# A change to a kernel

A Trainium2 kernel in raw Bass. Each change is traced through the code before it is run; then its result is given, and at the end why.

## The inputs

From the reference program:

~~~python
kernel_name = 'mk_hybrid_d1_jaxref_r4_d6ac92'
~~~

The reference program's inputs, by name, type and shape:

~~~text
L0_attn_a_x: float32 [8, 512, 256]
L0_attn_a_qk_w: float32 [256, 512]
L0_attn_a_qk_b: float32 [512]
L0_attn_a_lepe_w: float32 [3, 256, 256]
L0_attn_a_lepe_b: float32 [256]
L0_attn_b_ln1_w: float32 [256]
L0_attn_b_ln1_b: float32 [256]
L0_attn_b_ln2_w: float32 [256]
L0_attn_b_ln2_b: float32 [256]
L0_attn_b_time_decay: float32 [256]
L0_attn_b_time_first: float32 [256]
L0_attn_b_time_mix_k: float32 [1, 1, 256]
L0_attn_b_time_mix_v: float32 [1, 1, 256]
L0_attn_b_time_mix_r: float32 [1, 1, 256]
L0_attn_b_w_key: float32 [256, 256]
L0_attn_b_w_value: float32 [256, 256]
L0_attn_b_w_recept: float32 [256, 256]
L0_attn_b_w_output: float32 [256, 256]
L0_attn_b_f_time_mix_k: float32 [1, 1, 256]
L0_attn_b_f_time_mix_r: float32 [1, 1, 256]
L0_attn_b_f_w_key: float32 [256, 1024]
L0_attn_b_f_w_recept: float32 [256, 256]
L0_attn_b_f_w_value: float32 [1024, 256]
L0_ffn_gate_w: float32 [8, 256]
L0_ffn_w1: float32 [8, 256, 512]
L0_ffn_w2: float32 [8, 512, 256]
L0_ffn_w3: float32 [8, 256, 512]
~~~

## The kernel

This version passes the check below. Parts that the changes do not touch are left out, as marked.

~~~python
import concourse.bass as bass
from concourse import mybir
from contextlib import ExitStack
from dataclasses import dataclass, replace
F32 = mybir.dt.float32
F32R = mybir.dt.float32r
I32 = mybir.dt.int32
U32 = mybir.dt.uint32
ALU = mybir.AluOpType
ACT = mybir.ActivationFunctionType
AXX = mybir.AxisListType.X
P = 128
B, N, C = 8, 512, 256
TB = N // P
T = B * TB
KC = C // P
# ... lines 17 to 19 left out
HC = H // P
# ... lines 21 to 34 left out
PIECE = KC * H
PIECES = 6
F = 4 * C
FCH = F // P
# ... lines 39 to 68 left out
def wait_count(engine, sem, value):
    if isinstance(value, int) and value <= 0:
        return
    engine.wait_ge(sem, value)
def wait_apart(engine, sem, value, passed):
    wait_count(engine, sem, value)
    engine.sem_inc(passed, 1)
class OwnSteps:
    def __init__(self, engine, sem, per_round):
        self.engine, self.sem, self.per_round = engine, sem, per_round
        self.base, self.k = 0, 0
    def round(self, r):
        assert self.k in (0, self.per_round), (self.k, self.per_round)
        self.base, self.k = r * self.per_round, 0
    def link(self, ins, passed=None):
        self.k += 1
        ins.then_inc(self.sem, 1)
        self.engine.wait_ge(self.sem, self.base + self.k)
        if passed is not None:
            self.engine.sem_inc(passed, 1)
# ... lines 89 to 100 left out
        last = nc.vector.max(tp[:, j, :], lg[:, j, :])
    own.link(last, passed["dve"])
    for j in range(TB):
        last = nc.vector.max_index(ti[:, j, :], tp[:, j, :], lg[:, j, :])
# ... lines 105 to 111 left out
        last = nc.scalar.activation(ex[:, j, :], lg[:, j, :], ACT.Exp, bias=top[:, j:j + 1], accum_out=total[:, j:j + 1])
# ... lines 113 to 115 left out
        last = nc.scalar.activation(xg[:, j, C:RW], ex[:, j, :], ACT.Copy, scale=total[:, j:j + 1])
# ... lines 117 to 121 left out
class Shelf:
    def __init__(self, flat):
        self.flat, self.at = flat, 0
    def take(self, shape, dt=F32):
        width = 1
        for n in shape[1:]:
            width *= n
        part = self.flat[:, self.at:self.at + width]
        self.at += width
        if dt is not F32:
            part = part.bitcast(dt)
        if len(shape) == 3:
            return part.rearrange("p (a b) -> p a b", b=shape[2])
        if len(shape) == 4:
            return part.rearrange("p (a b c) -> p a b c", b=shape[2], c=shape[3])
        return part
# ... lines 138 to 140 left out
def overlaid(nc, tensors):
    with ExitStack() as ctx:
        return [ctx.enter_context(nc.sbuf_tensor(name, shape, dt)) for name, shape, dt in tensors]
# ... lines 144 to 157 left out
class Route:
    def __init__(self, hots, ranks, small, rounded, row_hot, block_hot, sent, bank, placed, late, by_pool, sem):
        self.late, self.by_pool = late, by_pool
        self.hot = Shelf(hots).take([P, TOPK, EX, T])
        s = Shelf(rounded)
        self.both_early, self.both_late = s.take([P, EX, TE]), [s.take([P, EX, hi - lo]) for lo, hi in late]
        self.spot, self.region = s.take([P, BW]), s.take([P, P])
        s = Shelf(ranks)
        self.earlier, self.rank, self.chosen = s.take([P, EX, TE]), s.take([P, EX, TE]), s.take([P, TOPK, EX, TE])
        s = Shelf(small)
        self.earlier_late, self.rank_late = ([s.take([P, EX, hi - lo]) for lo, hi in late] for _ in range(2))
        self.chosen_late = [s.take([P, TOPK, EX, hi - lo]) for lo, hi in late]
        self.lanef = s.take([P, TOPK, T])
        self.posf, self.posi = s.take([P, TOPK, T]), s.take([P, TOPK, T], I32)
        self.lane_at, self.block_at = s.take([P, TOPK, T], I32), s.take([P, TOPK, T], I32)
        self.counti = s.take([P, EX], I32)
        self.total, self.room, self.end, self.base, self.offset = (s.take([P, EX]) for _ in range(5))
        self.home, self.above, self.used, self.moved, self.scored = (s.take([P, EX]) for _ in range(5))
        self.dest, self.spare = s.take([P, 1]), s.take([P, BW])
        self.row_hot = [Shelf(f).take([P, TOPK, CH, P]) for f in row_hot]
        self.block_hot = [Shelf(f).take([P, TOPK, CH, RB]) for f in block_hot]
        self.sent = [Shelf(f).take([P, TOPK, CH, RB]) for f in sent]
        early_bank, late_bank, self.region_bank = bank
        cells = EX * TE
        self.before, self.all = early_bank[:, 0:cells], early_bank[:, cells:2 * cells]
        spans = [(2 * EX * (lo - TE), EX * (hi - lo)) for lo, hi in late]
        self.before_late = [late_bank[:, at:at + n] for at, n in spans]
        self.all_late = [late_bank[:, at + n:at + 2 * n] for at, n in spans]
        self.table = self.region_bank[:, P:P + BW]
        self.placed = placed
        self.own, self.both_ready, self.count_done = sem("r_own"), sem("r_both_ready"), sem("r_count_done")
        self.counts_read = sem("r_counts_read")
        self.block_hot_ready, self.row_hot_ready = sem("r_block_hot_ready"), sem("r_row_hot_ready")
        self.lanes_ready, self.pool_rows_ready = sem("r_lanes_ready"), sem("r_pool_rows_ready")
        self.sent_ready, self.sent_used = sem("r_sent_ready"), sem("r_sent_used")
        self.region_ready, self.spot_ready, self.table_done = sem("r_region_ready"), sem("r_spot_ready"), sem("r_table_done")
# ... lines 194 to 197 left out
    for part in r.earlier_late:
# ... lines 199 to 216 left out
    own.link(nc.vector.scalar_tensor_tensor(out=r.rank, in0=r.base.unsqueeze(2).to_broadcast([P, EX, TE]), scalar=float(P),
                                            in1=r.rank, op0=ALU.mult, op1=ALU.add))
# ... lines 219 to 268 left out
def send_tokens(nc, act, r, const, n):
# ... lines 270 to 273 left out
    for j in range(CH):
        t = n * CH + j
        last = nc.scalar.activation(r.sent[n % depth][:, :, j, :], r.block_hot[n % len(r.block_hot)][:, :, j, :], ACT.Copy,
                                    scale=const.token[:, t:t + 1])
# ... lines 278 to 308 left out
        own.link(nc.vector.scalar_tensor_tensor(out=r.offset, in0=r.base, scalar=float(P), in1=r.total, op0=ALU.mult, op1=ALU.add))
# ... lines 310 to 317 left out
    own.link(nc.vector.scalar_tensor_tensor(out=r.scored, in0=r.moved, scalar=1.0, in1=r.home, op0=ALU.mult, op1=ALU.mult,
                                            accum_out=r.dest))
# ... lines 320 to 342 left out
    both, before, everyone = (r.both_early, r.before, r.all) if n == 0 else (r.both_late[n - 1], r.before_late[n - 1], r.all_late[n - 1])
# ... lines 344 to 361 left out
def load_expert(sp, ring, w_split, n, piece, done):
    for half in range(2):
        part = slice(half * PIECE // 2, (half + 1) * PIECE // 2)
# ... lines 365 to 410 left out
def phase_attention(nc, x_dram, qk_w, qk_b, lepe_w, lepe_b, gate_s, cos_t, sin_t,
# ... lines 412 to 419 left out
    with ExitStack() as ctx:
        def sb(name, shape, dt=F32):
            return ctx.enter_context(nc.sbuf_tensor(name, shape, dt))
        def sem(name):
            sems.append(nc.alloc_semaphore(name))
            return sems[-1]
# ... lines 426 to 444 left out
        xn = [Shelf(f[:]).take([P, TB, C]) for f in xn_flat]
# ... lines 446 to 493 left out
        route = Route(lepe_flat[:], xn_flat[0][:], qk_flat[:], xnT_flat[2][:], [f[:] for f in (hi_flat, lo_flat, xnT_flat[0], *whi)],
                      [ex_flat[:, 0:2 * N], ex_flat[:, 2 * N:4 * N]] + [f[:].rearrange("p m n -> p (m n)") for f in (kB, kr, u, qr)], [f[:] for f in (lepe_hi_flat, lepe_lo_flat, xnT_flat[3], *wlo)],
                      (l1, q1, q0), placed, ((TE, T),), (1, 3), lambda name: sem("a_" + name))
# ... lines 497 to 508 left out
        def _(sp):
            xv = x_dram.rearrange("b (t p) c -> p (b t) c", p=P)
# ... lines 511 to 581 left out
        def _(act):
# ... lines 583 to 611 left out
            def normalise(dst, mvt, shifts, b, done):
                for j in range(TB):
                    last = nc.scalar.activation(dst[:, j, 0:C], tile_of(x, b, j), ACT.Identity, bias=shifts[:, j:j + 1],
                                                scale=mvt[:, j, 1:2])
# ... lines 616 to 900 left out
        def _(pe):
# ... lines 902 to 907 left out
            def gate_transposes(b):
                pe.wait_ge(xg_ready, b)
                transposes(xg, round_gate(b))
            def gate_products(b):
                pe.wait_ge(t_emptied, round_gate(b) + 1)
                for j in range(TB):
                    for k in range(KC):
                        last = nc.tensor.matmul(tb0[:, j * EX:(j + 1) * EX], xgT[:, k, j * P:(j + 1) * P], gate_s[:, k, :],
                                                start=(k == 0), stop=(k == KC - 1))
                last.then_inc(t_filled, 1)
# ... lines 918 to 1018 left out
def phase_experts(nc, tag, normed_dram, x_dram, stored, w_split, const, bank, passed, ring, first_in, placed, gathered, handed=None):
# ... lines 1020 to 1022 left out
    with ExitStack() as ctx:
        def sb(name, shape, dt=F32):
            return ctx.enter_context(nc.sbuf_tensor(tag + name, shape, dt))
        def sem(name):
            return ctx.enter_context(nc.semaphore(tag + name))
# ... lines 1028 to 1039 left out
        hT_hi, hT_lo = ([sb(f"hT_{part}{i}", [P, HC, P], F32R) for i in range(2)] for part in ("hi", "lo"))
# ... lines 1041 to 1050 left out
        silu_done, h_ready, hT_hi_ready, hT_ready, y_evac = (sem("silu_done"), sem("h_ready"), sem("hT_hi_ready"),
# ... lines 1052 to 1147 left out
        def _(dve):
# ... lines 1149 to 1166 left out
            def evacuate_x(i, par):
# ... lines 1168 to 1171 left out
                nc.vector.tensor_tensor(xT_lo[par][:], xt_bank[:, 0:C], xT_hi[par][:].bitcast(F32), ALU.subtract).then_inc(xT_ready, 1)
# ... lines 1173 to 1179 left out
            def low_h(i, par):
                dve.wait_ge(hT_hi_ready, i + 1)
                nc.vector.tensor_tensor(hT_lo[par][:].rearrange("p k t -> p (k t)"), th_bank[par][:],
                                        hT_hi[par][:].rearrange("p k t -> p (k t)").bitcast(F32), ALU.subtract).then_inc(hT_ready, 1)
            evacuate_x(0, 0)
            row_scores(0, 0)
            def step(i, q):
# ... lines 1187 to 1195 left out
                nc.vector.scalar_tensor_tensor(out=h[par][:], in0=g[par][:], scalar=score[par][:, 0:1], in1=b_bank[par][:],
                                               op0=ALU.mult, op1=ALU.mult).then_inc(h_ready, 1)
# ... lines 1198 to 1200 left out
        def _(pe):
            pe.sem_inc(y_done, 1)
# ... lines 1203 to 1222 left out
            def transpose_h(i, par):
                pe.wait_ge(h_ready, i + 1)
# ... lines 1225 to 1243 left out
            def step(i, q):
# ... lines 1245 to 1254 left out
                wait_count(pe, h_ready, i - 1)
# ... lines 1256 to 1265 left out
def phase_mix(nc, vec, w_key, w_value, w_recept, w_output, f_w_key, f_w_recept, f_w_value, gate_s,
              x_in, x_from, normed_dram, x_to, x, xg, stored, idx, const, bank, passed, ring, first_in, w_split, placed, gathered, handed, front_adds):
    ident, neg_half = const.ident, const.neg_half
    tbk, xb_ = bank[0:2], bank[2:8]
    y_last, add_last, added = handed
    CAP = 60.0
    with ExitStack() as ctx:
        def sb(name, shape, dt=F32):
# ... lines 1274 to 1284 stand in the diff
        bn, mv = sb("bn", [P, TB, 6]), sb("mv", [P, TB, 2])
        bn2, mv2, bng, mvg = sb("bn2", [P, TB, 6]), sb("mv2", [P, TB, 2]), sb("bng", [P, TB, 6]), sb("mvg", [P, TB, 2])
        shift2, shiftg = sb("shift2", [P, TB]), sb("shiftg", [P, TB])
        both, scales, shifts = sb("both", [P, TB, 2]), sb("scales", [P, T, 2]), sb("shifts", [P, T, 2])
# ... lines 1289 to 1302 stand in the diff
        w_time_in, w_in, prep = sem("w_time_in"), sem("w_in"), sem("prep")
# ... lines 1304 to 1306 left out
        own_f, own_m, own_m2, own_e, own_r, own_w, own_g, own_s = (sem("own_" + n) for n in ("f", "m", "m2", "e", "r", "w", "g", "s"))
        own_n, own_2, own_c = sem("own_n"), sem("own_2"), sem("own_c")
        a_ready, xb_added = sem("a_ready"), sem("xb_added")
        fk_hi_ready, fk_lo_ready, halved = sem("fk_hi_ready"), sem("fk_lo_ready"), sem("halved")
# ... lines 1311 to 1313 left out
        xn_ready, t_filled, t_emptied, mix_ready = sem("xn_ready"), sem("t_filled"), sem("t_emptied"), sem("mix_ready")
# ... lines 1315 to 1326 stand in the diff
            return isinstance(b, int) and b == value
        def round_xn(b):
            return b if isinstance(b, int) and b < 2 else 3 if static(b, 2) else 4 * b - 7
        def round_xn2(b):
            return 2 if static(b, 0) else 4 * b - 1 if static(b, B - 1) else 4 * b
        def round_gate(b):
            return 4 * b + 2 if static(b, B - 1) else 4 * b + 4 if static(b, B - 2) else 4 * b + 5 if static(b, B - 3) else 4 * b + 6
        def has_next(b, n):
            return not (isinstance(b, int) and b + n >= B)
        def has_before(b, n):
            return not (isinstance(b, int) and b < n)
# ... lines 1338 to 1345 left out
        def _(sp):
            def load_weight(dst, src, done):
                sp.dma_start(dst, src.rearrange("(k p) n -> p k n", p=P)).then_inc(done, 16)
# ... lines 1349 to 1351 left out
            for dst, src in ((wk_s[:], w_key), (wv_s[:], w_value), (wr_s[:], w_recept)):
                load_weight(dst, src, w_time_in)
            load_weight(fk_raw, f_w_key, fk_in)
# ... lines 1355 to 1361 stand in the diff
                sp.dma_start(token_rows(normed_dram, b), xg[:]).then_inc(rows_stored, 16)
# ... lines 1363 to 1365 left out
            def period(b):
                if has_before(b, 2):
# ... lines 1368 to 1378 left out
        def _(act):
# ... lines 1380 to 1383 left out
            def norm(b):
                act.wait_ge(rstd_ready, b + 1)
                act.sem_inc(passed["act"], 1)
                normalise(xn, lambda j: tile_of(x, b, j), lambda j: tile_of(scales, b, j)[:, 1:2],
                          lambda j: tile_of(shifts, b, j)[:, 1:2], xn_ready)
            def carry(b):
                wait_count(act, xb_added, b)
                act.wait_ge(rstd_ready, b + 1)
                act.sem_inc(passed["act"], 1)
# ... lines 1393 to 1397 left out
            def route_norm(b):
                act.wait_ge(rstdg_ready, b + 1)
                wait_count(act, rows_stored, 16 * b)
                act.sem_inc(passed["act"], 1)
                normalise(xg, lambda j: tile_of(x, b, j), lambda j: mvg[:, j, 1:2], lambda j: shiftg[:, j:j + 1], xg_ready)
            def evacuate_norm(dst, w, bias, r):
                act.wait_ge(t_filled, r + 1)
                for i in range(KC):
                    last = nc.scalar.activation(dst[:, i, 1:N + 1], tbk[i][:], ACT.Identity, bias=vec[bias][:, i:i + 1],
                                                scale=vec[w][:, i:i + 1])
# ... lines 1408 to 1411 left out
            def evacuate_xn2(b):
                wait_count(act, mix2_ready, 2 * b)
                evacuate_norm(xn2T, "ln2_w", "ln2_b", round_xn2(b))
            def evacuate(b, n, dst, src):
                act.wait_ge(kvr_done, 6 * b + n + 1)
                f, scale = (ACT.Tanh, 0.5) if dst is sg else (ACT.Copy, 1.0)
                nc.scalar.activation(dst[:, n % 2, :], xb_[src][:], f, scale=scale).then_inc(kvr_evac, 1)
# ... lines 1419 to 1422 left out
            def evacuate_v(b):
                evacuate(b, 2, v, 2)
                evacuate(b, 3, v, 3)
# ... lines 1426 to 1428 left out
            def gaps_of_step(b):
                act.wait_ge(rho_ready, b + 1)
                act.wait_ge(prep, 5)
                for i in range(KC):
                    last = nc.scalar.activation(d2[:, i, :], rho[:, i, :], ACT.Relu, scale=-1.0, bias=ngap[:, i:i + 1])
                last.then_inc(expd, 1)
                for i in range(KC):
                    last = nc.scalar.activation(d1[:, i, :], rho[:, i, :], ACT.Relu, bias=gap[:, i:i + 1])
                last.then_inc(expd, 1)
            def weights_of_step(b):
                act.wait_ge(expd, 6 * b + 1)
                nc.scalar.activation(d2[:], d2[:], ACT.Exp, scale=-1.0).then_inc(expd, 1)
                act.wait_ge(expd, 6 * b + 2)
                nc.scalar.activation(d1[:], d1[:], ACT.Exp, scale=-1.0).then_inc(expd, 1)
            def weight_of_first(b):
                act.wait_ge(expd, 6 * b + 2)
                nc.scalar.activation(rho[:], rho[:], ACT.Relu, scale=-1.0, bias=cap[:]).then_inc(expd, 1)
                act.wait_ge(expd, 6 * b + 5)
                nc.scalar.activation(rho[:], rho[:], ACT.Exp, scale=-1.0, bias=cap[:]).then_inc(expd, 1)
            def high_key(b):
                act.wait_ge(mix2_ready, 2 * b + 1)
                nc.scalar.activation(xfk_hi[:], xfk[:], ACT.Copy).then_inc(xfk_hi_ready, 1)
            def hidden(b):
# ... lines 1452 to 1460 stand in the diff
                    act.wait_ge(fr_done, 2 * b + h + 1)
                    nc.scalar.activation(fs[:, h, :], xb_[4 + h][:], ACT.Tanh, scale=0.5).then_inc(fs_ready, 1)
            def gate_rows(b):
                act.wait_ge(t_filled, round_gate(b) + 1)
                for i in range(KC):
                    last = nc.scalar.activation(xgT[:, i, :], tbk[i][:], ACT.Copy)
                last.then_inc(t_emptied, 1)
            def gate_logits(b):
                act.wait_ge(t_filled, round_gate(b) + 2)
                nc.scalar.activation(lg[:], tbk[0][:, 0:TB * EX].rearrange("p (t e) -> p t e", e=EX),
                                     ACT.Copy).then_inc(t_emptied, 1)
# ... lines 1472 to 1483 left out
            nc.scalar.activation(fk_hi[:], fk_raw, ACT.Copy).then_inc(fk_hi_ready, 1)
            evacuate_k(0)
            evacuate_xn(1)
            evacuate_v(0)
            gaps_of_step(0)
# ... lines 1489 to 1491 left out
            act.wait_ge(kvr_evac, 6)
            nc.scalar.activation(sg[:], sg[:], ACT.Identity, bias=1.0).then_inc(sg_raised, 1)
# ... lines 1494 to 1516 stand in the diff
                high_key(b)
                if has_next(b, 1):
                    weight_of_first(b + 1)
                if has_before(b, 2):
                    row_finish(b - 2)
                if has_next(b, 2):
# ... lines 1523 to 1552 left out
        def _(pool):
# ... lines 1554 to 1571 left out
            def add_mixed(b):
                wait_apart(pool, xb_ready, 2 * b + 2, passed["pool"])
                xt = sequence_tiles(x, b)
                nc.gpsimd.tensor_tensor(xt, xt, xb[:], ALU.add).then_inc(xb_added, 1)
            def add_channel(b, h):
                wait_apart(pool, xb_added, b + 1, passed["pool"])
                wait_apart(pool, sum_ready, 2 * b + h + 1, passed["pool"])
                first = b * TB + 2 * h
                xt = x[:, first:first + 2, :] if isinstance(b, int) else x[:, bass.ds(first, 2), :]
                nc.gpsimd.tensor_tensor(xt, xt, fs[:, h, :].rearrange("p (t c) -> p t c", c=C), ALU.add).then_inc(x3_ready, 1)
# ... lines 1582 to 1587 left out
            pool.wait_ge(num_ready, 1)
            pool.wait_ge(sg_raised, 1)
# ... lines 1590 to 1616 stand in the diff
                    last = nc.vector.bn_stats(bnt[:, j, :], src(j))
                own.link(last, passed["dve"])
# ... lines 1619 to 1621 left out
            def begin(b):
                f.round(b)
# ... lines 1624 to 1644 left out
            def mix_channel(b):
                dve.wait_ge(t_emptied, round_xn2(b) + 1)
                mixes(m2, xn2T, ((xfk, "f_time_mix_k"), (xfr, "f_time_mix_r")), b, mix2_ready)
            def low_key(b):
                dve.wait_ge(xfk_hi_ready, b + 1)
                nc.vector.tensor_tensor(xfk_lo[:], xfk[:], xfk_hi[:].bitcast(F32), ALU.subtract).then_inc(xfk_lo_ready, 1)
            def exponents(b):
                e_.round(b)
                for i in range(KC):
                    dve.wait_ge(kvr_evac, 6 * b + i + 1)
                    last = nc.vector.tensor_tensor_scan(eps[:, i, 1:N + 1], ndecay[:, i:i + 1].to_broadcast([P, N]),
                                                        k[:, i, :], EPS_INIT, ALU.add, ALU.max)
                e_.link(last)
                for i in range(KC):
# ... lines 1659 to 1682 stand in the diff
                dve.sem_inc(num_ready, 1)
# ... lines 1684 to 1701 stand in the diff
                w_.round(b)
                dve.wait_ge(a_ready, b + 1)
                for h in range(2):
                    dve.wait_ge(wo_done, 2 * b + h + 1)
                    t = xb[:, 2 * h:2 * h + 2, :].rearrange("p t c -> p (t c)")
                    nc.vector.tensor_tensor(t, t, xb_[h][:], ALU.add).then_inc(xb_ready, 1)
# ... lines 1708 to 1717 left out
            def softmax_end(b):
                dve.wait_ge(exp_done, b + 1)
                nc.vector.reciprocal(total[:], total[:]).then_inc(total_ready, 1)
            def finish(b, h):
                dve.wait_ge(fs_ready, 2 * b + h + 1)
                dve.wait_ge(vk_done, 2 * b + h + 1)
                nc.vector.scalar_tensor_tensor(out=fs[:, h, :], in0=fs[:, h, :], scalar=1.0, in1=xb_[2 + h][:],
                                               op0=ALU.add, op1=ALU.mult).then_inc(sum_ready, 1)
# ... lines 1726 to 1733 stand in the diff
            nc.vector.tensor_scalar(ndecay[:], decay[:], -1.0, None, ALU.mult).then_inc(prep, 1)
            nc.vector.tensor_tensor(gap[:], decay[:], vec["time_first"], ALU.subtract).then_inc(prep, 1)
            nc.vector.tensor_tensor(ngap[:], vec["time_first"], decay[:], ALU.subtract).then_inc(prep, 1)
# ... lines 1737 to 1740 left out
            mix_time(0)
            exponents(0)
# ... lines 1743 to 1749 stand in the diff
            def period(b):
                time_output(b)
                if has_before(b, 2):
                    softmax_begin(b - 2)
                if static(b, 0):
                    begin(b + 2)
                if has_next(b, 1):
# ... lines 1757 to 1773 stand in the diff
                if has_before(b, 1):
                    route_statistics(b - 1)
                if has_next(b, 1):
                    quotient(b + 1)
                if has_next(b, 2):
                    mix_time(b + 2)
                if static(b, B - 1):
# ... lines 1781 to 1784 left out
                    early_homes(nc, placing, route, const)
# ... lines 1786 to 1793 stand in the diff
            softmax_begin(B - 2)
            dve.wait_ge(x3_ready, 2 * B - 1)
# ... lines 1796 to 1801 left out
            dve.wait_ge(sum_ready, 2 * B)
            xt = x[:, T - 2:T, :]
            nc.vector.tensor_tensor(xt, xt, fs[:, 1, :].rearrange("p (t c) -> p t c", c=C), ALU.add).then_inc(x3_ready, 1)
# ... lines 1805 to 1826 left out
        def _(pe):
            def transposes(src, r):
                wait_count(pe, t_emptied, r)
                for i in range(KC):
                    for j in range(TB):
                        last = nc.tensor.transpose(tbk[i][:, j * P:(j + 1) * P], src[:, j, i * P:(i + 1) * P], ident[:])
                last.then_inc(t_filled, 1)
            def token_product(out, src, w, chunks):
                for j in range(2):
                    for i in range(chunks):
                        last = nc.tensor.matmul(out[:, j * C:(j + 1) * C], src(i, j), w[:, i, :],
                                                start=(i == 0), stop=(i == chunks - 1))
# ... lines 1839 to 1847 stand in the diff
                    last.then_inc(kvr_done, 1)
            def project_k(b):
                wait_count(pe, fs_ready, 2 * b - 2)
                project(b, 0, wk_s, xk, (4, 5))
            def project_v(b):
# ... lines 1853 to 1861 stand in the diff
                if static(b, 0):
                    pe.wait_ge(kvr_evac, 6)
                    pe.wait_ge(halved, 1)
                for h in range(2):
                    token_product(xb_[h], cut(gT, h), wo_s, KC).then_inc(wo_done, 1)
            def gate_products(b):
                pe.wait_ge(t_emptied, round_gate(b) + 1)
                for j in range(TB):
                    for i in range(KC):
                        last = nc.tensor.matmul(tbk[0][:, j * EX:(j + 1) * EX], xgT[:, i, j * P:(j + 1) * P], gate_s[:, i, :],
                                                start=(i == 0), stop=(i == KC - 1))
                last.then_inc(t_filled, 1)
# ... lines 1874 to 1896 stand in the diff
                    pe.wait_ge(kvr_evac, 6 * b + 12)
                else:
                    pe.wait_ge(xb_ready, 2 * b + 2)
                if static(b, 0):
                    pe.wait_ge(fk_lo_ready, 1)
                def key_product(m, w, src, start, stop):
# ... lines 1903 to 1906 left out
                for m in range(4):
                    if m == 2:
                        wait_count(pe, sum_ready, 2 * b - 1)
                    if m == 3:
                        wait_count(pe, sum_ready, 2 * b)
# ... lines 1912 to 1914 left out
                for m in range(FCH):
                    if m >= 4:
                        pe.wait_ge(h_relu, FCH * b + m - 3)
                        key_product(m, fk_hi, xfk_hi, True, False)
                        key_product(m, fk_lo, xfk_hi, False, False)
                    key_product(m, fk_hi, xfk_lo, False, True).then_inc(fk_done, 1)
# ... lines 1921 to 1935 left out
            pe.wait_ge(kvr_evac, 6)
            pe.wait_ge(fk_hi_ready, 1)
            pe.wait_ge(num_ready, 1)
            keep_busy(nc, xb_[4][:], fk_hi[:, 0, 0:P], fk_hi[:, 0, 0:N], 16)
            time_product(0)
            def period(b):
# ... lines 1942 to 1952 stand in the diff
                if has_next(b, 2):
                    pe.wait_ge(xn_ready, b + 3)
                    transposes(xn, round_xn(b + 2))
                pe.wait_ge(mix2_ready, 2 * b + 2)
                wait_count(pe, fs_ready, 2 * b)
                if has_next(b, 1):
                    pe.wait_ge(kvr_evac, 6 * b + 8)
                if static(b, B - 1):
# ... lines 1961 to 1971 stand in the diff
                    time_product(b + 1)
                if has_before(b, 1) and has_next(b, 1):
                    gate_products(b - 1)
# ... lines 1975 to 1992 left out
def build(nc, x_in, qk_w, qk_b, lepe_w, lepe_b, w_key, w_value, w_recept, w_output, f_w_key, f_w_recept, f_w_value,
# ... lines 1994 to 1997 left out
    with ExitStack() as ctx:
        def sb(name, shape, dt=F32):
            return ctx.enter_context(nc.sbuf_tensor(name, shape, dt))
# ... lines 2001 to 2011 left out
            before=sb("before", [P, P], F32R), expert_id=sb("expert_id", [P, EX, T]), lane=sb("lane", [P, P]),
# ... lines 2013 to 2018 left out
        bank = [ctx.enter_context(nc.psum_tensor(f"bank{i}", [P, N], F32)) for i in range(8)]
        passed = {engine: ctx.enter_context(nc.semaphore("passed_" + engine)) for engine in ("dve", "pool", "act")}
# ... lines 2021 to 2058 left out
~~~

## The check

Each version is built for the chip and then run in the instruction-level simulator with its race detector on. The run must end, and the outputs must be finite and agree with the reference within bounds. A version can fail by a data race, a semaphore race, a deadlock, NaN or inf, wrong values, a read of memory that it has not written, or a refusal by the build. The simulator fills memory that was never written with NaN and refuses most reads of bytes that still belong to an earlier tile. The race detector takes semaphore waits and drains, with what follows from them, as order. Queue order serves between TensorE's matmuls and transposes, except in the row-tile case below; on another engine it does not order a compute instruction's write after an earlier compute instruction's read, whatever the distance. It also counts as data races, when nothing orders them, two engines on one PSUM bank and 32-partition quadrant, reads included; two matmuls from different row tiles of one tiling mode into one bank and quadrant; and two Pool instructions in which different Q7 cores both read or both write the same 16 partitions, the cores being counted from each operand's start partition. A wait on an engine's compute instruction covers its earlier compute instructions. Most reads of SBUF or PSUM bytes last written under another tensor's name are refused, padding included.

## Change 1, to the kernel above

~~~diff
--- before.py
+++ after.py
@@ -1274,11 +1274,14 @@
             return ctx.enter_context(nc.sbuf_tensor("b_" + name, shape, dt))
         def sem(name):
             return ctx.enter_context(nc.semaphore("b_" + name))
-        over = overlaid(nc, [(f"b_over{i}", [P, KC * N], F32R) for i in range(13)])
-        flat = {n: sb(n, [P, KC * N])[:] for n in ("xk", "xv", "xr", "k", "v", "sg", "d1", "d2", "dv", "num", "rho", "den", "gT", "dT")}
-        flat.update({n: sb(n, [P, KC * (N + 1)])[:] for n in ("xnT", "eps", "al", "be")})
+        hT_lo, fv_lo, xfk_lo, *over = overlaid(nc, [("b_hT_lo", [P, FCH, N], F32R), ("b_fv_lo", [P, FCH, C], F32R),
+                                                    ("b_xfk_lo", [P, KC, N], F32R)]
+                                               + [(f"b_over{i}", [P, KC * N], F32R) for i in range(9)])
+        hT_raw, fv_raw, xfk = sb("hT_raw", [P, FCH, N]), sb("fv_raw", [P, FCH, C]), sb("xfk", [P, KC, N])
+        flat = {n: sb(n, [P, KC * N])[:] for n in ("xk", "xv", "xr", "k", "v", "sg", "d1", "d2", "rho", "dT", "be")}
+        flat.update({n: sb(n, [P, KC * (N + 1)])[:] for n in ("xnT", "eps")})
+        hT_hi, fv_hi = sb("hT_hi", [P, FCH, N], F32R), sb("fv_hi", [P, FCH, C], F32R)
         wk_s, wv_s, wr_s, wo_s, wf_s = (sb(f"w{n}", [P, KC, C]) for n in "kvrof")
-        fv_s = sb("fv", [P, FCH, C])
         fk_hi, fk_lo = sb("fk_hi", [P, KC, F], F32R), sb("fk_lo", [P, KC, F], F32R)
         decay, ndecay, cap = sb("decay", [P, KC]), sb("ndecay", [P, KC]), sb("cap", [P, 1])
         gap, ngap = sb("gap", [P, KC]), sb("ngap", [P, KC])
@@ -1289,14 +1292,15 @@
         xn = sb("xn", [P, TB, C])
         xk, xv, xr = (Shelf(flat[n]).take([P, KC, N]) for n in ("xk", "xv", "xr"))
         k, v, sg = (Shelf(flat[n]).take([P, KC, N]) for n in ("k", "v", "sg"))
-        den, rho, d1, d2, dT = (Shelf(flat[n]).take([P, KC, N]) for n in ("den", "rho", "d1", "d2", "dT"))
-        dv, num, gT = (Shelf(flat[n]).take([P, KC, N]) for n in ("dv", "num", "gT"))
-        xnT, eps, al, be = (Shelf(flat[n]).take([P, KC, N + 1]) for n in ("xnT", "eps", "al", "be"))
-        xb, xn2, xn2T = sb("xb", [P, TB, C]), xn, sb("xn2T", [P, KC, N + 1])
-        xfk, xfr = sb("xfk", [P, KC, N]), sb("xfr", [P, KC, N])
-        xfk_hi, xfk_lo = sb("xfk_hi", [P, KC, N], F32R), sb("xfk_lo", [P, KC, N], F32R)
-        hT, fs = sb("hT", [P, FCH, N]), sb("fs", [P, 2, N])
-        fk_raw = hT[:, 0:KC * F // N, :].rearrange("p (k a) n -> p k (a n)", k=KC)
+        rho, d1, d2, dT, be = (Shelf(flat[n]).take([P, KC, N]) for n in ("rho", "d1", "d2", "dT", "be"))
+        xnT, eps = (Shelf(flat[n]).take([P, KC, N + 1]) for n in ("xnT", "eps"))
+        dv, num, den, al = k, v, rho, eps[:, :, 1:N + 1]
+        gT = num
+        xn2T_flat = sb("xn2T", [P, KC * (N + 1)])
+        xb, xn2, xn2T = sb("xb", [P, TB, C]), xn, Shelf(xn2T_flat[:]).take([P, KC, N + 1])
+        xfr, xfk_hi, fs = sb("xfr", [P, KC, N]), sb("xfk_hi", [P, KC, N], F32R), sb("fs", [P, 2, N])
+        fk_raw = hT_raw[:, 0:KC * F // N, :].rearrange("p (k a) n -> p k (a n)", k=KC)
+        den_first = xfr
         xgT = sb("xgT", [P, KC, N])
         lg, tp, df = (sb(n, [P, TB, EX]) for n in ("lg", "tp", "df"))
         ti, total, top = sb("ti", [P, TB, EX], U32), sb("total", [P, TB]), sb("top", [P, TB])
@@ -1315,12 +1319,14 @@
         kvr_done, kvr_evac, rho_ready, expd = sem("kvr_done"), sem("kvr_evac"), sem("rho_ready"), sem("expd")
         own_num, sg_raised, fk_in = sem("own_num"), sem("sg_raised"), sem("fk_in")
         num_ready, g_ready = sem("num_ready"), sem("g_ready")
+        squared, h_lo_ready, fv_hi_ready, fv_lo_ready = sem("squared"), sem("h_lo_ready"), sem("fv_hi_ready"), sem("fv_lo_ready")
+        dv_ready, first_ready = sem("dv_ready"), sem("first_ready")
         wo_done, xb_ready, xn2_ready, mix2_ready = sem("wo_done"), sem("xb_ready"), sem("xn2_ready"), sem("mix2_ready")
         fk_done, h_relu, h_ready, fr_done = sem("fk_done"), sem("h_relu"), sem("h_ready"), sem("fr_done")
         fs_ready, vk_done, sum_ready, x3_ready, xg_ready = (sem("fs_ready"), sem("vk_done"), sem("sum_ready"), sem("x3_ready"),
                                                             sem("xg_ready"))
-        route = Route(flat["xnT"], flat["eps"], flat["al"], over[12][:], [o[:] for o in over[0:6]],
-                      [flat["be"], xn[:].rearrange("p t c -> p (t c)"), flat["dT"]], [o[:] for o in over[6:12]],
+        route = Route(flat["xnT"], flat["eps"], flat["be"], over[8][:], [o[:] for o in over[0:4]],
+                      [xn[:].rearrange("p t c -> p (t c)"), flat["dT"], xn2T_flat[:]], [o[:] for o in over[4:8]],
                       (xb_[5], xb_[5], xb_[0]), placed, ((TE, T - CH), (T - CH, T)), (), sem)
         block = ctx.enter_context(nc.Block(no_gpsimd_drain=True))
         def static(b, value):
@@ -1355,7 +1361,7 @@
             sp.wait_ge(added, 16 * NBLK)
             for b in range(FRONT, B):
                 sp.dma_start(sequence_tiles(x, b), token_rows(x_from, b)).then_inc(x_in[2], 16)
-            for dst, src in ((wo_s[:], w_output), (wf_s[:], f_w_recept), (fv_s[:], f_w_value)):
+            for dst, src in ((wo_s[:], w_output), (wf_s[:], f_w_recept), (fv_raw[:], f_w_value)):
                 load_weight(dst, src, w_in)
             def store_rows(b):
                 sp.wait_ge(row_ready, b + 1)
@@ -1452,9 +1458,9 @@
                 wait_count(act, vk_done, 2 * b)
                 for m in range(FCH):
                     act.wait_ge(fk_done, FCH * b + m + 1)
-                    nc.scalar.activation(hT[:, m, :], xb_[m % 4][:], ACT.Relu).then_inc(h_relu, 1)
+                    nc.scalar.activation(hT_raw[:, m, :], xb_[m % 4][:], ACT.Relu).then_inc(h_relu, 1)
                     act.wait_ge(h_relu, FCH * b + m + 1)
-                    nc.scalar.activation(hT[:, m, :], hT[:, m, :], ACT.Square).then_inc(h_ready, 1)
+                    nc.scalar.activation(hT_hi[:, m, :], hT_raw[:, m, :], ACT.Square).then_inc(h_ready, 1)
             def receptance(b):
                 wait_count(act, x3_ready, 2 * b)
                 for h in range(2):
@@ -1494,23 +1500,22 @@
             carry(0)
             act.wait_ge(w_in, 48)
             nc.scalar.activation(wo_s[:], wo_s[:], ACT.Copy, scale=0.5).then_inc(halved, 1)
-            nc.scalar.activation(fv_s[:], fv_s[:], ACT.Copy, scale=0.5).then_inc(halved, 1)
+            nc.scalar.activation(fv_raw[:], fv_raw[:], ACT.Copy, scale=0.5).then_inc(halved, 1)
+            act.wait_ge(halved, 2)
+            nc.scalar.activation(fv_hi[:], fv_raw[:], ACT.Copy).then_inc(fv_hi_ready, 1)
             def period(b):
                 if has_before(b, 2):
                     gate_logits(b - 2)
                 if has_next(b, 1):
                     evacuate_k(b + 1)
                 norm2(b)
+                if has_next(b, 1):
+                    evacuate_v(b + 1)
+                evacuate_xn2(b)
+                if has_next(b, 1):
+                    gaps_of_step(b + 1)
                 if has_before(b, 2):
                     row_exp(b - 2)
-                if has_next(b, 1):
-                    evacuate_v(b + 1)
-                if static(b, 0):
-                    evacuate_xn2(b)
-                if has_next(b, 1):
-                    gaps_of_step(b + 1)
-                if not static(b, 0):
-                    evacuate_xn2(b)
                 if has_next(b, 1):
                     weights_of_step(b + 1)
                     evacuate_r(b + 1)
@@ -1590,27 +1595,53 @@
             for i in range(KC):
                 nc.gpsimd.tensor_tensor(num[:, i, :], rho[:, i, :], v[:, i, :], ALU.mult).then_inc(own_num, 1)
                 pool.wait_ge(own_num, 3 * i + 1)
-                nc.gpsimd.tensor_tensor(num[:, i, :], num[:, i, :], al[:, i, 0:N], ALU.add).then_inc(own_num, 1)
+                nc.gpsimd.tensor_tensor(num[:, i, 1:N], num[:, i, 1:N], al[:, i, 0:N - 1], ALU.add).then_inc(own_num, 1)
                 pool.wait_ge(own_num, 3 * i + 2)
                 nc.gpsimd.tensor_tensor(num[:, i, :], num[:, i, :], sg[:, i, :], ALU.mult).then_inc(own_num, 1)
+            def low_hidden(b, m):
+                wait_apart(pool, h_ready, FCH * b + m + 2, passed["pool"])
+                raw = hT_raw[:, m:m + 2, :]
+                nc.gpsimd.tensor_tensor(raw, raw, raw, ALU.mult).then_inc(squared, 1)
+                wait_apart(pool, squared, (FCH * b + m + 2) // 2 if isinstance(b, int) else FCH // 2 * b + m // 2 + 1, passed["pool"])
+                nc.gpsimd.tensor_tensor(hT_lo[:, m:m + 2, :], raw, hT_hi[:, m:m + 2, :].bitcast(F32), ALU.subtract).then_inc(h_lo_ready, 1)
+            def decayed_value(b):
+                wait_apart(pool, kvr_evac, 6 * b + 4, passed["pool"])
+                wait_apart(pool, expd, 6 * b + 3, passed["pool"])
+                wait_apart(pool, rho_ready, b + 1, passed["pool"])
+                nc.gpsimd.tensor_tensor(dv[:], d2[:], v[:], ALU.mult).then_inc(dv_ready, 1)
+            def first_value(b):
+                wait_apart(pool, expd, 6 * b + 6, passed["pool"])
+                wait_apart(pool, dv_ready, b + 1, passed["pool"])
+                nc.gpsimd.tensor_tensor(num[:], rho[:], v[:], ALU.mult).then_inc(first_ready, 1)
+            pool.wait_ge(fv_hi_ready, 1)
+            nc.gpsimd.tensor_tensor(fv_lo[:], fv_raw[:], fv_hi[:].bitcast(F32), ALU.subtract).then_inc(fv_lo_ready, 1)
             def period(b):
                 rstd(mv2, shift2, own_2, var2_ready, rstd2_ready, b)
+                if has_before(b, 1):
+                    low_hidden(b - 1, FCH - 2)
+                add_mixed(b)
                 if has_next(b, 2):
                     rstd_in(b + 2)
+                if has_next(b, 1):
+                    decayed_value(b + 1)
+                    first_value(b + 1)
                 if has_before(b, 1):
+                    add_channel(b - 1, 0)
                     add_channel(b - 1, 1)
+                low_hidden(b, 0)
+                if has_before(b, 1):
                     rstd(mvg, shiftg, own_c, varg_ready, rstdg_ready, b - 1)
-                if has_next(b, 1):
-                    wait_apart(pool, num_ready, b + 2, passed["pool"])
-                add_mixed(b)
-                add_channel(b, 0)
+                for m in range(2, FCH - 2, 2):
+                    low_hidden(b, m)
             over_periods(pool, period)
+            low_hidden(B - 1, FCH - 2)
+            add_channel(B - 1, 0)
             rstd(mvg, shiftg, own_c, varg_ready, rstdg_ready, B - 1)
             first_gather(nc, pool, gathered, normed_dram, stored)
         @block.vector
         def _(dve):
             f, m_, m2, e_, r_, w_, g_, s_ = (OwnSteps(dve, sm, n) for sm, n in (
-                (own_f, 1), (own_m, 1), (own_m2, 1), (own_e, 1), (own_r, 6), (own_w, 1), (own_g, 1), (own_s, 1)))
+                (own_f, 1), (own_m, 1), (own_m2, 1), (own_e, 1), (own_r, 5), (own_w, 1), (own_g, 1), (own_s, 1)))
             placing = OwnSteps(dve, route.own, 0)
             def statistics(src, bnt, mvt, own, done):
                 for j in range(TB):
@@ -1659,24 +1690,20 @@
                     last = nc.vector.scalar_tensor_tensor(out=rho[:, i, :], in0=k[:, i, :], scalar=vec["time_first"][:, i:i + 1],
                                                           in1=eps[:, i, 0:N], op0=ALU.add, op1=ALU.subtract)
                 last.then_inc(rho_ready, 1)
-            def decayed_value(b):
+            def denominator(b):
                 r_.round(b)
-                dve.wait_ge(kvr_evac, 6 * b + 4)
-                dve.wait_ge(expd, 6 * b + 3)
-                r_.link(nc.vector.tensor_tensor(dv[:], d2[:], v[:], ALU.mult))
                 dve.wait_ge(expd, 6 * b + 4)
-            def denominator(b):
                 for i in range(KC):
-                    last = nc.vector.tensor_tensor_scan(be[:, i, 1:N + 1], d1[:, i, :], d2[:, i, :], 0.0, ALU.mult, ALU.add)
-                dve.wait_ge(expd, 6 * b + 6)
-                nc.vector.tensor_tensor(num[:], rho[:], v[:], ALU.mult)
+                    last = nc.vector.tensor_tensor_scan(be[:, i, :], d1[:, i, :], d2[:, i, :], 0.0, ALU.mult, ALU.add)
                 r_.link(last)
-                nc.vector.tensor_tensor(den[:], rho[:], be[:, :, 0:N], ALU.add)
             def numerator(b):
+                dve.wait_ge(dv_ready, b + 1)
                 for i in range(KC):
-                    last = nc.vector.tensor_tensor_scan(al[:, i, 1:N + 1], d1[:, i, :], dv[:, i, :], 0.0, ALU.mult, ALU.add)
+                    last = nc.vector.tensor_tensor_scan(al[:, i, :], d1[:, i, :], dv[:, i, :], 0.0, ALU.mult, ALU.add)
+                dve.wait_ge(first_ready, b + 1)
+                nc.vector.tensor_tensor(den[:, :, 1:N], rho[:, :, 1:N], be[:, :, 0:N - 1], ALU.add)
                 r_.link(last)
-                r_.link(nc.vector.tensor_tensor(num[:], num[:], al[:, :, 0:N], ALU.add))
+                r_.link(nc.vector.tensor_tensor(num[:, :, 1:N], num[:, :, 1:N], al[:, :, 0:N - 1], ALU.add))
             def quotient(b):
                 dve.wait_ge(kvr_evac, 6 * b + 6)
                 r_.link(nc.vector.scalar_tensor_tensor(out=num[:], in0=sg[:], scalar=1.0, in1=num[:], op0=ALU.add, op1=ALU.mult))
@@ -1684,18 +1711,26 @@
                 r_.link(nc.vector.reciprocal(den[:], den[:]))
                 nc.vector.tensor_tensor(gT[:], num[:], den[:], ALU.mult).then_inc(g_ready, 1)
             def first_quotient():
+                r_.round(0)
+                dve.wait_ge(kvr_evac, 4)
+                dve.wait_ge(expd, 3)
+                r_.link(nc.vector.tensor_tensor(dv[:], d2[:], v[:], ALU.mult))
+                dve.wait_ge(expd, 4)
                 for i in range(KC):
-                    nc.vector.tensor_tensor_scan(al[:, i, 1:N + 1], d1[:, i, :], dv[:, i, :], 0.0, ALU.mult, ALU.add)
+                    nc.vector.tensor_tensor_scan(al[:, i, :], d1[:, i, :], dv[:, i, :], 0.0, ALU.mult, ALU.add)
                 for i in range(KC):
-                    last = nc.vector.tensor_tensor_scan(be[:, i, 1:N + 1], d1[:, i, :], d2[:, i, :], 0.0, ALU.mult, ALU.add)
+                    last = nc.vector.tensor_tensor_scan(be[:, i, :], d1[:, i, :], d2[:, i, :], 0.0, ALU.mult, ALU.add)
                 r_.link(last)
+                dve.sem_inc(dv_ready, 1)
+                dve.sem_inc(first_ready, 1)
                 dve.wait_ge(expd, 6)
-                r_.link(nc.vector.tensor_tensor(den[:], rho[:], be[:, :, 0:N], ALU.add))
+                nc.vector.tensor_copy(den_first[:, :, 0:1], rho[:, :, 0:1])
+                r_.link(nc.vector.tensor_tensor(den_first[:, :, 1:N], rho[:, :, 1:N], be[:, :, 0:N - 1], ALU.add))
                 dve.sem_inc(num_ready, 1)
-                r_.link(nc.vector.reciprocal(den[:], den[:]))
+                r_.link(nc.vector.reciprocal(den_first[:], den_first[:]))
                 for i in range(KC):
                     dve.wait_ge(own_num, 3 * i + 3)
-                    last = nc.vector.tensor_tensor(gT[:, i, :], num[:, i, :], den[:, i, :], ALU.mult)
+                    last = nc.vector.tensor_tensor(gT[:, i, :], num[:, i, :], den_first[:, i, :], ALU.mult)
                 last.then_inc(g_ready, 1)
                 r_.pad()
             def time_output(b):
@@ -1726,8 +1761,6 @@
             nc.vector.memset(xnT[:, :, 0:1], 0.0)
             nc.vector.memset(xn2T[:, :, 0:1], 0.0)
             nc.vector.memset(eps[:, :, 0:1], EPS_INIT)
-            nc.vector.memset(al[:, :, 0:1], 0.0)
-            nc.vector.memset(be[:, :, 0:1], 0.0)
             dve.wait_ge(x_in[0], 16)
             begin(0)
             dve.wait_ge(prep, 2)
@@ -1743,7 +1776,6 @@
             mix_time_key(1)
             dve.wait_ge(fk_hi_ready, 1)
             nc.vector.tensor_tensor(fk_lo[:], fk_raw, fk_hi[:].bitcast(F32), ALU.subtract).then_inc(fk_lo_ready, 1)
-            decayed_value(0)
             first_quotient()
             mix_time_rest(1)
             dve.wait_ge(x_in[2], 16 * (B - 2))
@@ -1757,17 +1789,16 @@
                     exponents(b + 1)
                 if has_next(b, 2) and not static(b, 0):
                     begin(b + 2)
+                mix_channel(b)
+                low_key(b)
                 if has_before(b, 2):
                     softmax_end(b - 2)
                 if static(b, B - 1):
                     dve.wait_ge(top_taken, B - 2)
                     early_choices(nc, placing, route, idx, const)
-                mix_channel(b)
-                low_key(b)
                 if has_before(b, 1):
+                    finish(b - 1, 0)
                     finish(b - 1, 1)
-                if has_next(b, 1):
-                    decayed_value(b + 1)
                 if has_next(b, 1):
                     denominator(b + 1)
                     numerator(b + 1)
@@ -1786,8 +1817,8 @@
                     for n in range(4):
                         hot_blocks(nc, dve, route, const.lane, n)
                         hot_rows(nc, dve, route, const.lane, n)
-                finish(b, 0)
             over_periods(dve, period)
+            finish(B - 1, 0)
             for n in range(4, EARLY):
                 hot_blocks(nc, dve, route, const.lane, n)
                 hot_rows(nc, dve, route, const.lane, n)
@@ -1839,9 +1870,9 @@
                 return last
             def cut(src, h):
                 return lambda i, j: src[:, i, (2 * h + j) * P:(2 * h + j + 1) * P]
-            def project(b, n, w, src, banks):
+            def project(b, n, w, src, banks, chunks=range(KC)):
                 pe.wait_ge(mix_ready, 3 * b + n + 1)
-                for c in range(KC):
+                for c in chunks:
                     for i in range(KC):
                         last = nc.tensor.matmul(xb_[banks[c]][:], w[:, i, c * P:(c + 1) * P], src[:, i, :],
                                                 start=(i == 0), stop=(i == KC - 1))
@@ -1853,9 +1884,9 @@
                 wait_count(pe, sum_ready, 2 * b - 3)
                 wait_count(pe, h_relu, FCH * (b - 1))
                 project(b, 1, wv_s, xv, (2, 3))
-            def project_r(b):
+            def project_r(b, chunks=range(KC)):
                 wait_count(pe, xb_ready, 2 * b)
-                project(b, 2, wr_s, xr, (0, 1))
+                project(b, 2, wr_s, xr, (0, 1), chunks)
             def time_product(b):
                 pe.wait_ge(g_ready, b + 1)
                 wait_count(pe, h_relu, FCH * b)
@@ -1874,23 +1905,24 @@
             def gate_transposes(b):
                 pe.wait_ge(xg_ready, b + 1)
                 transposes(xg, round_gate(b))
-            def value_tile(out, src, j):
+            def value_hi(b, h):
+                if has_next(b, 2):
+                    pe.wait_ge(kvr_evac, 6 * b + 15 + h)
+                pe.wait_ge(h_relu, FCH * b + FCH)
+                pe.wait_ge(h_ready, FCH * b + FCH)
+                for j in range(2):
+                    for i in range(FCH):
+                        out, part = xb_[2 + h][:, j * C:(j + 1) * C], hT_hi[:, i, (2 * h + j) * P:(2 * h + j + 1) * P]
+                        nc.tensor.matmul(out, part, fv_hi[:, i, :], start=(i == j == 0), stop=False, skip_group_check=True)
+                        nc.tensor.matmul(out, part, fv_lo[:, i, :], start=False, stop=False, skip_group_check=True)
+            def value_lo(b, h):
                 for i in range(FCH):
-                    last = nc.tensor.matmul(out[:, j * C:(j + 1) * C], src(i, j), fv_s[:, i, :], start=(i == 0), stop=(i == FCH - 1))
-                return last
-            def value_product(b, h):
-                if h == 1:
-                    if has_next(b, 2):
-                        pe.wait_ge(kvr_evac, 6 * b + 16)
-                    pe.wait_ge(h_relu, FCH * b + FCH)
-                pe.wait_ge(h_ready, FCH * b + FCH)
-                if static(b, B - 1) and h == 0:
-                    value_tile(xb_[2], cut(hT, 0), 0)
-                    gate_transposes(b - 1)
-                    value_tile(xb_[2], cut(hT, 0), 1).then_inc(vk_done, 1)
-                    gate_products(b - 1)
-                else:
-                    token_product(xb_[2 + h], cut(hT, h), fv_s, FCH).then_inc(vk_done, 1)
+                    if i % 2 == 0:
+                        pe.wait_ge(h_lo_ready, FCH // 2 * b + i // 2 + 1)
+                    for j in range(2):
+                        last = nc.tensor.matmul(xb_[2 + h][:, j * C:(j + 1) * C], hT_lo[:, i, (2 * h + j) * P:(2 * h + j + 1) * P],
+                                                fv_hi[:, i, :], start=False, stop=(i == FCH - 1), skip_group_check=True)
+                last.then_inc(vk_done, 1)
             def key_products(b):
                 pe.wait_ge(xfk_hi_ready, b + 1)
                 if has_next(b, 1):
@@ -1942,11 +1974,17 @@
                 if has_next(b, 1):
                     project_k(b + 1)
                     project_v(b + 1)
-                    project_r(b + 1)
+                    project_r(b + 1, (0,))
                 pe.wait_ge(xn2_ready, b + 1)
                 transposes(xn2, round_xn2(b))
+                if has_next(b, 1):
+                    project_r(b + 1, (1,))
+                if static(b, 1):
+                    pe.wait_ge(fv_lo_ready, 1)
                 if has_before(b, 1):
-                    value_product(b - 1, 1)
+                    for h in range(2):
+                        value_hi(b - 1, h)
+                        value_lo(b - 1, h)
                 if static(b, B - 1):
                     count_choices(nc, pe, route, const, 0)
                 key_products(b)
@@ -1961,11 +1999,13 @@
                     pe.wait_ge(route.counts_read, 1)
                 for h in range(2):
                     token_product(xb_[4 + h], cut(xfr, h), wf_s, KC).then_inc(fr_done, 1)
-                if static(b, 0):
-                    pe.wait_ge(halved, 2)
-                value_product(b, 0)
                 if static(b, B - 1):
-                    value_product(b, 1)
+                    value_hi(b, 0)
+                    gate_transposes(b - 1)
+                    value_hi(b, 1)
+                    gate_products(b - 1)
+                    value_lo(b, 0)
+                    value_lo(b, 1)
                 if has_before(b, 1) and has_next(b, 1):
                     gate_transposes(b - 1)
                 if has_next(b, 1):
~~~

### Trace

**1. The diff by hunk.**
- Buffers: `hT_lo`, `fv_lo`, `xfk_lo` and nine `over` tensors are overlaid. `hT_raw`, `fv_raw`, `xfk` and 11 + 2 `flat` buffers follow, then `hT_hi`, `fv_hi`.
- Aliases: `dv, num, den, al = k, v, rho, eps[:, :, 1:N + 1]`, `gT = num`, `den_first = xfr`.
- Semaphores: `squared`, `h_lo_ready`, `fv_hi_ready`, `fv_lo_ready`, `dv_ready`, `first_ready`. Route gets four row and four sent buffers, with `be` as `small` and `xn2T_flat` among `block_hot`.
- SP: `f_w_value` loads into `fv_raw`.
- ACT: relu into `hT_raw`, square into `hT_hi`, `fv_hi` split, new order in `period`.
- Pool: `low_hidden`, `decayed_value`, `first_value`, `fv_lo`, new order, changed tail.
- DVE: `own_r` goes from 6 to 5, scans are shifted by one column, `first_quotient` is extended, and both `finish` calls move to the next period.
- PE: `project` takes `chunks`; `value_hi`/`value_lo` replace `value_product`, and for b-1 both halves move into period b.

**2. Space.** Old changed bytes per partition: 14·4096 + 4·4104 + `fv` 8192 + `xfk` and `xfk_lo` 8192 + `hT` 16384 = 106528. New: 16384 + 8192 + 4096 + 11·4096 + 2·4104 + 16384 + 8192 = 106512. There is no growth.

**3. Overlay names.** Is any byte read under a stale name? The first three overlaid tensors match `hT_raw`, `fv_raw`, `xfk` in order and size, so `hT_lo` shares bytes with `hT_raw`. Pool squares `raw` under its own name, then writes `hT_lo`, which PE reads. The next relu rewrites `hT_raw` before it is read again, and that relu waits on `fk_done`, which follows `value_lo(b-1)` on PE. `xfk_lo` and `fv_lo` follow the same write-then-read pattern. No stale read here.

**4. `own_r` count.** `denominator` links once, `numerator` twice and `quotient` twice, which makes 5. `first_quotient` links four times and then pads; the body of `pad` is left out.

**5. Aliases of the recurrence.**
- `dv` overwrites `k`: Pool waits `rho_ready` b+1, so the reads of `k` are over.
- `num` overwrites `v`: `first_value` waits on its own `dv_ready`.
- `den` overwrites `rho`: DVE waits `first_ready` first.
- `al` overwrites `eps`: the scan waits `dv_ready`, which follows `rho_ready`.
- `evacuate_k(b+1)` waits `kvr_done`, which PE issues after `time_product(b)` waited on `g_ready` b+1, so the scans over `dv` have ended.

These orders hold on the printed lines.

**6. `dv_ready` from two engines.** DVE's `sem_inc` gives 1; Pool gives 2 in `decayed_value(1)`. Pool waits `rho_ready` 2 first, and DVE raises that in `exponents(1)`, after `first_quotient`. The increments are ordered.

**7. PSUM accumulation in `value_hi`/`value_lo`.** `start=(i == j == 0)` opens the bank once. The Trainium skill's PSUM page states that such a first matmul clears the written bits of the whole bank over the quadrants it writes, so the j=1 columns overwrite first and add later. For banks 2 and 3 in period b, the wait `kvr_evac, 6 * b + 15 + h` with argument b-1 gives 6b+9+h, which is the evacuation of v(b+1). So the intended order is `project_v(b+1)` first, and then the values of b-1 in the same banks.

**8. What does `project_v` itself wait for?** The unchanged lines are `wait_count(pe, sum_ready, 2 * b - 3)` and `wait_count(pe, h_relu, FCH * (b - 1))`. Period b calls `project_v(b + 1)`, so the first wait is `sum_ready` >= 2b-1.
- b=0: the value is -1 and the wait is skipped.
- b=1: `sum_ready` >= 1.
- b=4: `sum_ready` >= 7.
- b=7: `has_next(b, 1)` is false, so there is no call.

**9. Who raises `sum_ready` to 2b-1?** `finish(b, h)` ends with `.then_inc(sum_ready, 1)`. The users `sum_ready, 2 * b + h + 1` in `add_channel` and `2 * b - 1`, `2 * b` in `key_products` agree with a count from zero and no head start. Value 2b-1 is therefore `finish(b-1, 0)`.

Before the change, `finish(b, 0)` stood at the end of DVE's period b, fed by `value_product(b, 0)` at the end of PE's period b. `finish(b-1, 0)` was thus done from earlier PE work.

**10. After the change.** PE's period 0 has no value product: the trailing block is under `static(b, B - 1)`. PE's period 1 runs `project_k(2)`, `project_v(2)`, `project_r(2, (0,))`, the transposes, `project_r(2, (1,))`, and only then `value_hi(0, 0)` and `value_lo(0, 0)`.

`project_v(2)` waits `sum_ready` >= 1. That increment is `finish(0, 0)` in DVE's period 1, which has `dve.wait_ge(vk_done, 2 * b + h + 1)`, that is `vk_done` >= 1. The only increment of `vk_done` in the printed lines is `last.then_inc(vk_done, 1)` in `value_lo`, and its first call is `value_lo(0, 0)`, behind `project_v(2)` on the same PE queue.

**11. Is there a way round?** Can PE pass the blocked matmul? The TensorE page of the Trainium skill says matmuls start in program order and only weight loads are pulled ahead; the wait is moreover a separate `wait_ge` in PE's program. Does DVE reach `finish(0, 0)` another way? It stands after `mix_channel(1)`, whose `t_emptied` wait needs `transposes(xn2, ...)`, also behind `project_v(2)` on PE. That is a second edge of the cycle. Left-out lines 1921 to 1935 could in principle hold an increment, but the other `sum_ready` waits would then free banks 2 and 3 too early.

The cycle also exists for every later b: `sum_ready` can be at most 2b-2 at that point, against 2b-1 asked.

**12. Remaining places, briefly.** Pool's `low_hidden(b-1, FCH - 2)` waits `h_ready` 8b, from ACT's earlier period, so it adds no cycle. Route buffers are reused in period B-1, after `time_output(B-1)`. The waits of `hot_rows` with four slots are left out.

**13. Weighing.** The wait in `project_v` kept the old count while its producer moved behind it on PE. This stop is certain on every schedule and arrives in period 1, long before the route part. The printed lines up to there show neither a race nor a refused operand. The forecast is that PE stops at `project_v(2)` with `sum_ready` at 0, DVE stops behind it, and the run does not end.

Verdict before the run: it deadlocks (chance of passing: 4 in 100).

### Result

The version deadlocked.

~~~text
DeadlockException: Deadlock detected!
simulate(): machine quiescent with 13 timeline(s) still parked — deadlock:
  Core 0: ACT waits for PE, PE waits for DVE, DVE waits for ACT.
  The program has branches, so an instruction said to be still to come may never run.
  Core 0: ACT is stuck at I-7104 (Activation, kernel.py:1424): b_kvr_done (Sem184) is 14 and must be >= 15. PE I-9324 (Matmult, kernel.py:1877) would add 1, but comes 2 instructions after I-9322, where PE is stuck; 15 more instructions would add to it.
  Core 0: PE is stuck at I-9322 (EventSemaphore, just before kernel.py:1877): b_sum_ready (Sem209) is 0 and must be >= 1. DVE I-8513 (TensorScalarPtr, kernel.py:1759) would add 1, but comes 7 instru
~~~

## Trying a fix

Step 10 found this wait: PE I-9322 is `project_v(2)` with `b_sum_ready` 0 against 1, and ACT's `b_kvr_done` 14 against 15 is `evacuate_v(2)` behind it. The cut message leaves DVE before `finish(0, 0)`. The wait must end at `finish(b - 3, 1)`, count 2b-4.

~~~diff
--- before.py
+++ after.py
@@ -1882,5 +1882,5 @@
                 project(b, 0, wk_s, xk, (4, 5))
             def project_v(b):
-                wait_count(pe, sum_ready, 2 * b - 3)
+                wait_count(pe, sum_ready, 2 * b - 4)
                 wait_count(pe, h_relu, FCH * (b - 1))
                 project(b, 1, wv_s, xv, (2, 3))
~~~

In period b, `project_v(b + 1)` then asks for 2b-2, which `finish(b - 2, 1)` supplies in period b-1. That read ends the previous value use of banks 2 and 3, and `h_relu` covers the key products, so no bank race opens. PE's other `sum_ready` waits stand behind `value_lo` and hold. The risk is in parts the stop hid: left-out ACT order against Pool's `low_hidden(b, 0)`, and route buffers with four slots. Passing is likelier than not. Chance of passing: 77 in 100.

The patched version passed the check.

The pass confirms that the one count was the fault and that the left-out ACT order and the route buffers, named as risks, do not stop the run. The patch cures it: it lowers a wait that could not be met to a count that can be, and keeps order after `finish(b - 3, 1)`. The reported ring is not step 10's own cycle, which runs through `vk_done`: DVE stopped before that wait and waited for ACT. Both rings contain the same `sum_ready` wait of PE, which the patch lowers. It gives up no part of the change, and no printed line shows another place to mend. No hunk was tested alone, and the patched version was not run on a chip.

## Why change 1 failed

The rule is from the code: PE cannot wait for a count that needs its own later matmul. In the passing kernel the wait was met because `value_product(b, 0)` and `finish(b, 0)` stood late in period b, before `project_v` of the next. A chip would hang too; the Trainium skill's hang page lists unsatisfiable semaphore waits as a cause.

The trace in hindsight. The forecast was right. Steps 8 to 10 decided it and hold. Step 1 overstates two moves: `finish(b - 1, 1)` and the value product of b-1 with `h` 1 already stood in period b, so only the halves with `h` 0 moved to the next period. Step 11 named the `t_emptied` edge through `transposes(xn2, ...)`; the reported ring passes through ACT at `evacuate_v(2)`, which that step did not list. Step 11's caveat about lines 1921 to 1935 is settled: `sum_ready` is 0, so no head start exists. Steps 4 and 12 rested partly on left-out lines (`pad`, the waits of `hot_rows`). The deadlock came before the route part, but the patched version ran through it and passed, so neither hid a fault that the check finds.

To carry over. When a consumer's work is moved to a later period, recompute every unchanged wait that counts that consumer's semaphore, and check that the awaited increment does not need something queued later on the waiting engine.
